# A change to a kernel

A Trainium2 kernel in Tile for eight cores. Each change is traced through the code before it is run; then its result is given, and at the end why.

## The inputs

From the reference program:

~~~python
kernel_name = 'mk_prb_d1_jaxref_r8_2f543c'
~~~

The reference program's inputs, by name, type and shape, before any split over the cores:

~~~text
L0_attn_hidden_states: bfloat16 [4, 512, 256]
L0_attn_Wq: bfloat16 [256, 4096]
L0_attn_Wk: bfloat16 [256, 512]
L0_attn_Wv: bfloat16 [256, 512]
L0_attn_Wo: bfloat16 [4096, 256]
L0_attn_q_norm_w: bfloat16 [128]
L0_attn_k_norm_w: bfloat16 [128]
L0_ffn_w_gating: bfloat16 [2, 256, 1024]
L0_ffn_w_linear: bfloat16 [1024, 256]
~~~

## The kernel

This version passes the check below.

~~~python
from contextlib import ExitStack
import ml_dtypes
import numpy as np
import concourse.tile as tile
from concourse import bass, mybir
from concourse.replica_groups import CoreAddress, get_dma_mask_from_physical, logical_to_physical_core_id
BF = mybir.dt.bfloat16
F32 = mybir.dt.float32
U16 = mybir.dt.uint16
I32 = mybir.dt.int32
ALU = mybir.AluOpType
ACTF = mybir.ActivationFunctionType
ET = mybir.EngineType
P = 128
NT = 4
EPS_LN = 1e-5
EPS_RMS = 1e-6
NARM = 256
GROUP = [list(range(8))]
LAG = 3
DEN_MAX = 1e20
def input_shard_spec():
    b = ("core_a", "core_b")
    return {
        "L0_attn_hidden_states": (b, None, None),
        "L0_attn_Wq": (None, "hbm"),
        "L0_attn_Wk": (None, "hbm"),
        "L0_attn_Wv": (None, "hbm"),
        "L0_attn_Wo": ("hbm", None),
        "L0_ffn_w_gating": (None, None, "hbm"),
        "L0_ffn_w_linear": ("hbm", None),
    }
def _rope():
    inv = (1.0 / 1000000.0 ** (np.arange(0, 128, 2, dtype=np.float32) / 128)).astype(np.float32)
    f = np.outer(np.arange(512, dtype=np.float32), inv).astype(np.float32)
    e = np.concatenate([f, f], -1).T
    s = np.sin(e)
    s[:64] *= -1
    return np.ascontiguousarray(np.stack([np.cos(e), s], 1).astype(ml_dtypes.bfloat16))
def _to_rank0(arm, rank):
    base = arm.logical - arm.logical % 8
    dst = logical_to_physical_core_id(base, arm.node_id_4)
    src = logical_to_physical_core_id(base + rank, arm.node_id_4)
    to = CoreAddress.from_physical(dst)
    return to.pnc, to.rid, get_dma_mask_from_physical(src, dst)
def kernel(tc: tile.TileContext, ins: dict, outs: list) -> None:
    nc = tc.nc
    out = outs[0]
    hid = ins["L0_attn_hidden_states"]
    V, S, G, T, SP = nc.vector, nc.scalar, nc.gpsimd, nc.tensor, nc.sync
    with ExitStack() as ctx:
        cctx = ExitStack()
        cst = ctx.enter_context(tc.tile_pool(name="cst", bufs=1))
        wk = ctx.enter_context(tc.tile_pool(name="wk", bufs=2))
        psQ = ctx.enter_context(tc.tile_pool(name="psQ", bufs=2, space=bass.MemoryType.PSUM))
        psB = ctx.enter_context(tc.tile_pool(name="psB", bufs=1, space=bass.MemoryType.PSUM))
        psS = ctx.enter_context(tc.tile_pool(name="psS", bufs=2, space=bass.MemoryType.PSUM))
        psO = ctx.enter_context(tc.tile_pool(name="psO", bufs=1, space=bass.MemoryType.PSUM))
        psT = ctx.enter_context(tc.tile_pool(name="psT", bufs=1, space=bass.MemoryType.PSUM))
        def c(shape, dt, name):
            return cst.tile(shape, dt, name=name)
        x_sb = c([P, NT, 256], BF, "x_sb")
        wk_sb = c([P, 2, 256], BF, "wk_sb")
        wv_sb = c([P, 2, 256], BF, "wv_sb")
        rp = c([P, 2, 512], BF, "rp")
        wrow = c([1, 2, 256], BF, "wrow")
        one = c([1, 1], BF, "one")
        wq_sb = c([P, 2, 2048], BF, "wq_sb")
        wg_sb = c([P, 4, 512], BF, "wg_sb")
        wl_sb = c([P, 4, 256], BF, "wl_sb")
        wo_sb = c([P, 16, 256], BF, "wo_sb")
        ident = c([P, P], BF, "ident")
        swp = c([P, P], BF, "swp")
        inv128 = c([P, 1], BF, "inv128")
        wf = c([P, 4], F32, "wf")
        epsc = c([P, 2], F32, "epsc")
        tabs = [c([P, 2, 512], BF, "tab0"), c([P, 2, 512], BF, "tab1")]
        xn32 = c([P, NT, 256], F32, "xn32")
        xnb = c([P, NT, 256], BF, "xnb")
        xm = c([P, NT, 256], BF, "xm")
        xq = c([P, NT, 256], BF, "xq")
        xT = c([P, 2, 512], BF, "xT")
        xqT = c([P, 2, 512], BF, "xqT")
        kf = c([P, 2, 512], BF, "kf")
        rk = c([P, 2, 4], F32, "rk")
        v1 = c([P, NT, 2, 130], BF, "v1")
        wgq = c([P, 4, 512], BF, "wgq")
        wgm = c([P, 4, 512], BF, "wgm")
        wlq = c([P, 1024], BF, "wlq")
        wlm = c([P, 1024], BF, "wlm")
        gl = c([P, 4, 512], BF, "gl")
        ab = c([P, 4, 512], BF, "ab")
        am = c([P, 4, 512], BF, "am")
        act = c([P, 4, 512], BF, "act")
        oT = c([P, 16, 512], BF, "oT")
        qfs = c([P, 16, 512], BF, "qfs")
        kfn = c([P, 2, 512], BF, "kfn")
        ok = c([P, 4], F32, "ok")
        okb = c([P, 1], BF, "okb")
        flag = c([1, 16], F32, "flag")
        flags = c([1, 8, 16], F32, "flags")
        flagi = c([1, 1], I32, "flagi")
        mine_all = c([P, NT, 256], BF, "mine_all")
        recs = c([P, 16, 4], F32, "recs")
        mines = {qt: c([P, 256], BF, f"mine{qt}") for qt in range(NT)}
        recvs = {qt: c([P, 8, 256], BF, f"recv{qt}") for qt in range(NT)}
        rope = nc.inline_tensor(_rope(), name="rope_table")
        def v3(a):
            return a.rearrange("p (j n) -> p j n", j=4)
        units = [dict(kind="k", g=g) for g in range(2)]
        for qt in range(NT - 1, -1, -1):
            for u4 in range(4):
                units.append(dict(kind="q", qt=qt, u4=u4, g=u4 // 2))
        NU = len(units)
        def get(i):
            return units[i] if 0 <= i < NU else None
        def pe_proj(u):
            ps = u["ps"] = psQ.tile([P, 512], F32, name="qps", tag="qps")
            if u["kind"] == "k":
                for k in range(2):
                    T.matmul(ps[:], wk_sb[:, k, u["g"] * P : (u["g"] + 1) * P], xT[:, k, :], start=(k == 0), stop=(k == 1))
            else:
                qt = u["qt"]
                for j in range(4):
                    h = u["u4"] * 4 + j
                    for k in range(2):
                        T.matmul(ps[:, j * P : (j + 1) * P], wq_sb[:, k, h * P : (h + 1) * P], xT[:, k, qt * P : (qt + 1) * P], start=(k == 0), stop=(k == 1))
        def act_evac(u):
            u["qb"] = wk.tile([P, 512], BF, name="qb", bufs=5)
            u["sq"] = wk.tile([P, 512], BF, name="sq", bufs=3)
            u["qs"] = wk.tile([P, 512], BF, name="qs", bufs=5)
            S.copy(out=u["qb"][:], in_=u["ps"][:])
            if u["kind"] == "q":
                S.activation(out=u["sq"][:], in_=u["ps"][:], func=ACTF.Square)
            else:
                G.tensor_tensor(out=u["sq"][:], in0=u["qb"][:], in1=u["qb"][:], op=ALU.mult)
            if u.get("pe_swap"):
                return
            SP.dma_start(out=u["qs"][0:64, :], in_=u["qb"][64:128, :])
            SP.dma_start(out=u["qs"][64:128, :], in_=u["qb"][0:64, :])
        def tab_of(u, i):
            if u["kind"] == "k":
                return v3(tabs[1][:, i, :])
            return tabs[0][:, i, u["qt"] * P : (u["qt"] + 1) * P].unsqueeze(1).to_broadcast([P, 4, P])
        def pe_swap(u):
            u["qs"] = psS.tile([P, 512], F32, name="qsp", tag="s")
            T.matmul(u["qs"][:], swp[:], u["qb"][:], start=True, stop=True)
        def pe_ssq(u):
            pool, tag = (psB, "ss") if u["kind"] == "q" else (psT, "tp")
            u["ss"] = pool.tile([P, 512], F32, name="ss" + u["kind"], tag=tag)
            for j in range(4):
                T.matmul(u["ss"][:, j : j + 1], u["sq"][:, j * P : (j + 1) * P], inv128[:], start=True, stop=True)
        def act_rsqrt(u):
            ln = wk.tile([P, 4], F32, name="ln")
            S.activation(out=ln[:], in_=u["ss"][:, 0:4], func=ACTF.Ln, bias=epsc[:, 0:1])
            if u["kind"] == "k":
                dst = rk[:, u["g"], :]
            else:
                u["rq"] = wk.tile([P, 4], BF, name="rq")
                dst = u["rq"][:]
            S.activation(out=dst, in_=ln[:], func=ACTF.Exp, scale=-0.5)
        def pe_bcast(u):
            for j in range(4):
                T.matmul(u["ss"][:, j * P : (j + 1) * P], u["rq"][:, j : j + 1].to_broadcast([P, P]), ident[:], start=True, stop=True)
        def dve_t(u):
            u["t"] = wk.tile([P, 512], BF, name="rt", bufs=4)
            V.tensor_tensor(out=v3(u["t"][:]), in0=v3(u["qb"][:]), in1=tab_of(u, 0), op=ALU.mult)
        def pool_u(u, eng=None):
            u["u"] = wk.tile([P, 512], BF, name="ru", bufs=4)
            (eng or G).tensor_tensor(out=v3(u["u"][:]), in0=v3(u["qs"][:]), in1=tab_of(u, 1), op=ALU.mult)
        def dve_fin(u, mid=None):
            if u["kind"] == "k":
                V.tensor_tensor(out=kf[:, u["g"], :], in0=u["t"][:], in1=u["u"][:], op=ALU.add)
                return
            V.tensor_tensor(out=u["t"][:], in0=u["t"][:], in1=u["u"][:], op=ALU.add)
            if mid:
                mid()
            u["qf"] = qfs[:, u["qt"] * 4 + u["u4"], :]
            V.tensor_tensor(out=u["qf"], in0=u["t"][:], in1=u["ss"][:], op=ALU.mult)
        def pe_s(u, kt):
            s = psS.tile([P, 512], F32, name="s", tag="s")
            u.setdefault("s", {})[kt] = s
            T.matmul(s[:], kf[:, u["g"], kt * P : (kt + 1) * P], u["qf"], start=True, stop=True)
        def act_exp(u, kt):
            pt = wk.tile([P, 512], BF, name=f"pt{kt}", tag=f"pt{kt}", bufs=3)
            u.setdefault("pt", {})[kt] = pt
            S.activation(out=pt[:], in_=u["s"][kt][:], func=ACTF.Exp, scale=rk[:, u["g"], kt : kt + 1])
        def pool_mask(u):
            pt = u["pt"][u["qt"]]
            G.affine_select(out=pt[:], in_=pt[:], compare_op=ALU.is_ge, fill=0.0, base=0, pattern=[[0, 4], [1, P]], channel_multiplier=-1)
        def pe_pv(u, b):
            if b == 0:
                u["o"] = psO.tile([P, 2, 512], F32, name="o", tag="o")
            qt = u["qt"]
            kts = kt_order(qt)[1:] + [qt]
            for j in (2 * b, 2 * b + 1):
                for i, kt in enumerate(kts):
                    T.matmul(u["o"][:, b, (j % 2) * 129 : (j % 2) * 129 + 129], u["pt"][kt][:, j * P : (j + 1) * P], v1[:, kt, u["g"], 0:129], start=(i == 0), stop=(i == qt))
        def kt_order(qt):
            return [qt] + list(range(qt))
        def dve_norm(u, mid=None):
            ov = u["o"][:, :, 0:258].rearrange("p b (j e) -> p b j e", j=2)
            rec = recs[:, u["qt"] * 4 + u["u4"], :].rearrange("p (b j o) -> p b j o", b=2, o=1)
            V.reciprocal(out=rec, in_=ov[:, :, :, 128:129])
            if mid:
                mid()
            u["on"] = wk.tile([P, 512], BF, name="on", bufs=3)
            V.tensor_tensor(out=u["on"][:].rearrange("p (b j d) -> p b j d", b=2, j=2), in0=ov[:, :, :, 0:128], in1=rec.to_broadcast([P, 2, 2, 128]), op=ALU.mult)
        def pe_tr(u):
            u["tp"] = psT.tile([P, 4, P], BF, name="tpo", tag="tp")
            for j in range(4):
                T.transpose(u["tp"][:, j, :], u["on"][:, j * P : (j + 1) * P], ident[:])
        def dve_ot(u):
            V.tensor_copy(out=oT[:, u["u4"] * 4 : u["u4"] * 4 + 4, u["qt"] * P : (u["qt"] + 1) * P], in_=u["tp"][:])
        def y_mm(y, qt, ffn_part, heads, start, stop):
            jobs = [(act[:, m, qt * P : (qt + 1) * P], wlq[:, m * 256 : (m + 1) * 256]) for m in range(4)] if ffn_part else []
            jobs += [(oT[:, h, qt * P : (qt + 1) * P], wo_sb[:, h, :]) for h in heads]
            for i, (l, r) in enumerate(jobs):
                T.matmul(y, l, r, start=start and i == 0, stop=stop and i == len(jobs) - 1)
        def y_evac(y, qt, first=True):
            if first:
                V.scalar_tensor_tensor(out=mines[qt][:], in0=x_sb[:, qt, :], scalar=0.5, in1=y, op0=ALU.mult, op1=ALU.add)
            else:
                V.tensor_tensor(out=mines[qt][:], in0=mines[qt][:], in1=y, op=ALU.add)
        def y_out(qt, ffn_part=True, heads=range(16), first=True):
            y = psT.tile([P, 256], F32, name="y", tag="tp")
            y_mm(y[:], qt, ffn_part, heads, True, True)
            y_evac(y[:], qt, first)
        def e4m3_m(m, src):
            V.tensor_scalar(m.bitcast(U16), src.bitcast(U16), 0x7F80, None, ALU.bitwise_and)
            V.tensor_scalar(m, m, 2.0**-6, 24.0, ALU.max, ALU.mult)
        def e4m3_r(dst, src, m):
            V.tensor_tensor(out=dst, in0=src, in1=m, op=ALU.add)
            V.tensor_tensor(out=dst, in0=dst, in1=m, op=ALU.subtract)
        bgq, pbgq = [], []
        def quant2(pairs, pool_sub):
            for dst, src, eb, m in pairs:
                bgq.append(lambda m=m, eb=eb: V.tensor_scalar(m.bitcast(U16), eb.bitcast(U16), 0x7F80, None, ALU.bitwise_and))
            for dst, src, eb, m in pairs:
                bgq.append(lambda m=m: V.tensor_scalar(m, m, 2.0**-6, 24.0, ALU.max, ALU.mult))
            for dst, src, eb, m in pairs:
                bgq.append(lambda dst=dst, src=src, m=m: V.tensor_tensor(out=dst, in0=src, in1=m, op=ALU.add))
                if pool_sub:
                    bgq[-1].then_pool = lambda dst=dst, m=m: G.tensor_tensor(out=dst, in0=dst, in1=m, op=ALU.subtract)
            for dst, src, eb, m in pairs:
                if not pool_sub:
                    bgq.append(lambda dst=dst, src=src, m=m: V.tensor_tensor(out=dst, in0=dst, in1=m, op=ALU.subtract))
        def pop(k=1):
            for _ in range(k):
                if bgq:
                    f = bgq.pop(0)
                    f()
                    if hasattr(f, "then_pool"):
                        pbgq.append(f.then_pool)
        def xq_tr():
            tp = psT.tile([P, NT, 2, P], BF, name="tpq", tag="tp")
            for t in range(NT):
                for k in range(2):
                    T.transpose(tp[:, t, k, :], xq[:, t, k * P : (k + 1) * P], ident[:])
            V.tensor_copy(out=xqT[:].rearrange("p k (t q) -> p t k q", t=NT), in_=tp[:])
        def ffn():
            S.preload_act_table_set("gelu_apprx_tanh_and_others")
            go = psO.tile([P, 2, 512], F32, name="go", tag="o")
            for mp in range(2):
                for mm in range(2):
                    m = mp * 2 + mm
                    gp = psS.tile([P, 512], F32, name="gp", tag="s")[:] if mp == 0 else go[:, mm, :]
                    for k in range(2):
                        T.matmul(gp, wgq[:, k, m * P : (m + 1) * P], xqT[:, k, :], start=(k == 0), stop=(k == 1))
                    S.activation(out=gl[:, m, :], in_=gp, func=ACTF.Gelu_apprx_tanh)
                for mm in range(2):
                    m = mp * 2 + mm
                    up = psQ.tile([P, 512], F32, name="up", tag="qps")
                    for k in range(2):
                        T.matmul(up[:], wgq[:, 2 + k, m * P : (m + 1) * P], xqT[:, k, :], start=(k == 0), stop=(k == 1))
                    V.tensor_tensor(out=ab[:, m, :], in0=gl[:, m, :], in1=up[:], op=ALU.mult)
            S.preload_act_table_set("natural_log_exp_and_others")
        def send(qt):
            for arm in tc.SwitchCoreId([ET.Pool], n=NARM):
                rank = arm.logical % 8
                if rank:
                    pnc, rid, mask = _to_rank0(arm, rank)
                    cc.remote_dma(recvs[qt][:, rank, :], mines[qt][:], remote_sem=cc.sems[qt], pid=pnc, routing_id=rid, dma_engine_mask=mask)
                else:
                    total = sum(_to_rank0(arm, r)[2].bit_count() for r in range(1, 8))
                    cc.wait_entry_barrier(synchronizes=[recvs[qt][:]])
                    cc.wait_inc(cc.sems[qt], total, acquire=[recvs[qt][:]])
        def check_dens():
            V.tensor_reduce(out=ok[:, 0:1], in_=recs[:].rearrange("p u j -> p (u j)"), op=ALU.max, axis=mybir.AxisListType.X)
            V.tensor_reduce(out=ok[:, 1:2], in_=recs[:].rearrange("p u j -> p (u j)"), op=ALU.min, axis=mybir.AxisListType.X)
            V.tensor_scalar(ok[:, 2:3], ok[:, 0:1], DEN_MAX, None, ALU.is_le)
            V.scalar_tensor_tensor(out=okb[:], in0=ok[:, 1:2], scalar=1.0 / DEN_MAX, in1=ok[:, 2:3], op0=ALU.is_ge, op1=ALU.mult)
            fp = psS.tile([P, 512], F32, name="fp", tag="s")
            T.matmul(fp[0:1, 0:1], okb[:], inv128[:], start=True, stop=True)
            V.tensor_scalar(flag[:], fp[0:1, 0:1].to_broadcast([1, 16]), -128.0, 128.0, ALU.mult, ALU.add)
            cc.remote_dma_broadcast_einops(flags[:], flag[:], remote_sem=cc.sems[NT], repeat="R p f -> S p R f")
        def final(qt, rc, own=True):
            rv = rc[qt][:].rearrange("p (b two) f -> p b two f", two=2)
            fin = wk.tile([P, 4, 256], BF, name="fin")
            if own:
                V.tensor_tensor(out=fin[:, 0, :], in0=mines[qt][:], in1=rc[qt][:, 1, :], op=ALU.add)
                V.tensor_tensor(out=fin[:, 1:4, :], in0=rv[:, 1:4, 0, :], in1=rv[:, 1:4, 1, :], op=ALU.add)
            else:
                V.tensor_tensor(out=fin[:], in0=rv[:, :, 0, :], in1=rv[:, :, 1, :], op=ALU.add)
            SP.dma_start(out=out[:, qt * P : (qt + 1) * P, :].rearrange("b p f -> p b f"), in_=fin[:])
        def fallback():
            for g in range(2):
                rkb = wk.tile([P, 4], BF, name="rkb")
                V.tensor_copy(out=rkb[:], in_=rk[:, g, :])
                bc = psB.tile([P, 512], F32, name="bc", tag="ss")
                for j in range(4):
                    T.matmul(bc[:, j * P : (j + 1) * P], rkb[:, j : j + 1].to_broadcast([P, P]), ident[:], start=True, stop=True)
                V.tensor_tensor(out=kfn[:, g, :], in0=kf[:, g, :], in1=bc[:], op=ALU.mult)
            qff = qfs[:].rearrange("p u n -> p (u n)")
            with tc.For_i(0, 8) as hh:
                for qt in range(NT):
                    for g in range(2):
                        nk = (qt + 1) * P
                        s = psS.tile([P, 512], F32, name="sfb", tag="s")
                        T.matmul(s[:, 0:nk], qff[:, bass.ds(hh * P + (qt * 2048 + g * 1024), P)], kfn[:, g, 0:nk], start=True, stop=True)
                        sf = wk.tile([P, 512], F32, name="sf")
                        V.tensor_copy(out=sf[:, 0:nk], in_=s[:, 0:nk])
                        G.affine_select(out=sf[:, nk - P : nk], in_=sf[:, nk - P : nk], compare_op=ALU.is_ge, fill=-3.0e38, base=0, pattern=[[-1, P]], channel_multiplier=1)
                        nm = wk.tile([P, 2], F32, name="nm")
                        V.tensor_reduce(out=nm[:, 0:1], in_=sf[:, 0:nk], op=ALU.max, axis=mybir.AxisListType.X)
                        V.tensor_scalar(nm[:, 1:2], nm[:, 0:1], -1.0, None, ALU.mult)
                        p = wk.tile([P, 512], BF, name="pfb")
                        S.activation(out=p[:, 0:nk], in_=sf[:, 0:nk], func=ACTF.Exp, bias=nm[:, 1:2])
                        tp = psT.tile([P, 4, P], BF, name="tfb", tag="tp")
                        for kt in range(qt + 1):
                            T.transpose(tp[:, kt, :], p[:, kt * P : (kt + 1) * P], ident[:])
                        pt = wk.tile([P, 4, P], BF, name="ptf")
                        V.tensor_copy(out=pt[:, 0 : qt + 1, :], in_=tp[:, 0 : qt + 1, :])
                        o = psO.tile([P, 2, 512], F32, name="ofb", tag="o")
                        for kt in range(qt + 1):
                            T.matmul(o[:, 0, 0:129], pt[:, kt, :], v1[:, kt, g, 0:129], start=(kt == 0), stop=(kt == qt))
                        rec = wk.tile([P, 1], F32, name="recf")
                        V.reciprocal(out=rec[:], in_=o[:, 0, 128:129])
                        on = wk.tile([P, P], BF, name="onf")
                        V.tensor_scalar(on[:], o[:, 0, 0:128], rec[:], None, ALU.mult)
                        to = psT.tile([P, P], BF, name="tof", tag="tp")
                        T.transpose(to[:], on[:], ident[:])
                        V.tensor_copy(out=oT[:, bass.ds(hh + g * 8, 1), qt * P : (qt + 1) * P], in_=to[:].unsqueeze(1))
            with tc.For_i(0, NT) as qi:
                y = psT.tile([P, 256], F32, name="yfb", tag="tp")
                for m in range(4):
                    T.matmul(y[:], act[:, m, bass.ds(qi * P, P)], wlq[:, m * 256 : (m + 1) * 256], start=(m == 0), stop=False)
                for h in range(16):
                    T.matmul(y[:], oT[:, h, bass.ds(qi * P, P)], wo_sb[:, h, :], start=False, stop=(h == 15))
                V.scalar_tensor_tensor(out=mine_all[:, bass.ds(qi, 1), :], in0=x_sb[:, bass.ds(qi, 1), :], scalar=0.5, in1=y[:].unsqueeze(1), op0=ALU.mult, op1=ALU.add)
            with tc.collective(replica_groups=GROUP, shared_outs=[recvs[q][:] for q in range(NT)], sems=NT) as cf:
                for qt in range(NT):
                    cf.remote_dma_broadcast_einops(recvs[qt][:], mine_all[:, qt, :], remote_sem=cf.sems[qt], repeat="R p f -> S p R f")
                for qt in range(NT):
                    cf.wait_inc(cf.sems[qt], 16, acquire=[recvs[qt][:]])
            for qt in range(NT):
                final(qt, recvs, own=False)
        with tc.manual_schedule(engines={ET.PE, ET.Activation, ET.DVE, ET.Pool, ET.SP}):
            xv = hid[0].rearrange("(t p) f -> p t f", p=P)
            wqv = ins["L0_attn_Wq"][:, :].rearrange("(c p) n -> p c n", p=P)
            SP.dma_start(out=x_sb[:, 0:2, :], in_=xv[:, 0:2, :])
            S.dma_start(out=x_sb[:, 2:4, :], in_=xv[:, 2:4, :])
            SP.dma_start(out=wk_sb[:], in_=ins["L0_attn_Wk"][:, :].rearrange("(c p) n -> p c n", p=P))
            for i, nm in enumerate(("L0_attn_q_norm_w", "L0_attn_k_norm_w")):
                w = ins[nm][:].rearrange("(o r d) -> o r d", o=1, r=1).to_broadcast([1, 2, P])
                S.dma_start(out=wrow[:, i, :].rearrange("o (r d) -> o r d", r=2), in_=w)
            S.preload_act_table_set("natural_log_exp_and_others")
            SP.dma_start(out=rp[:], in_=rope[:, :, :])
            for u4 in range(4):
                SP.dma_start(out=wq_sb[:, :, u4 * 512 : (u4 + 1) * 512], in_=wqv[:, :, u4 * 512 : (u4 + 1) * 512])
                if u4 == 0:
                    SP.dma_start(out=wv_sb[:], in_=ins["L0_attn_Wv"][:, :].rearrange("(c p) n -> p c n", p=P))
                if u4 == 1:
                    SP.dma_start(out=wg_sb[:], in_=ins["L0_ffn_w_gating"][:, :, :].rearrange("g (c p) n -> p (g c) n", p=P))
            V.memset(epsc[:, 0:1], EPS_RMS)
            V.memset(epsc[:, 1:2], EPS_LN)
            V.memset(one[:], 1.0)
            G.memset(ident[:], 0.0)
            G.affine_select(out=ident[:], in_=ident[:], compare_op=ALU.not_equal, fill=1.0, base=0, pattern=[[-1, P]], channel_multiplier=1)
            G.memset(inv128[:], 1.0 / 128.0)
            G.memset(v1[:, :, :, 128:130], 1.0)
            G.dma_start(out=wl_sb[:], in_=ins["L0_ffn_w_linear"][:, :].rearrange("(c p) n -> p c n", p=P))
            G.dma_start(out=wo_sb[:], in_=ins["L0_attn_Wo"][:, :].rearrange("(h p) n -> p h n", p=P))
            V.tensor_copy(out=swp[:, 0:64], in_=ident[:, 64:128])
            V.tensor_copy(out=swp[:, 64:128], in_=ident[:, 0:64])
            mv = c([P, NT, 2], F32, "mv")
            rs = c([P, NT], F32, "rs")
            rl = c([P, NT], F32, "rl")
            nmr = c([P, NT], F32, "nmr")
            sts = [wk.tile([P, 6], F32, name="st", bufs=4) for t in range(NT)]
            for t in range(NT):
                V.bn_stats(out=sts[t][:], in_=x_sb[:, t, :])
            for t in range(NT):
                V.bn_aggr(out=mv[:, t, :], in_=sts[t][:])
            S.activation(out=rl[:], in_=mv[:, :, 1], func=ACTF.Ln, bias=epsc[:, 1:2])
            S.activation(out=rs[:], in_=rl[:], func=ACTF.Exp, scale=-0.5)
            wps = psT.tile([P, 512], F32, name="wps", tag="tp")
            for i in range(2):
                for j in range(2):
                    T.matmul(wps[:, 2 * i + j : 2 * i + j + 1], wrow[:, i, 64 * j : 64 * j + P], one[:], start=True, stop=True)
            V.tensor_copy(out=wf[:, 0:2], in_=wps[:, 0:2])
            V.tensor_scalar(wf[:, 2:4], wps[:, 2:4], 128.0**-0.5, None, ALU.mult)
            V.scalar_tensor_tensor(out=nmr[:], in0=mv[:, :, 0], scalar=-1.0, in1=rs[:], op0=ALU.mult, op1=ALU.mult)
            for t in range(NT):
                V.tensor_scalar(xnb[:, t, :], x_sb[:, t, :], rs[:, t : t + 1], nmr[:, t : t + 1], ALU.mult, ALU.add)
            for j in range(2):
                S.activation(out=tabs[1][:, j, :], in_=rp[:, j, :], func=ACTF.Copy, scale=wf[:, 2 + j : 3 + j])
                G.tensor_scalar(tabs[0][:, j, :], rp[:, j, :], wf[:, j : j + 1], None, ALU.mult)
            for t, (pool, tag) in enumerate(((psT, "tp"), (psS, "s"), (psS, "s"), (psB, "ss"))):
                tp = pool.tile([P, 2, P], BF, name="tpx", tag=tag)
                for k in range(2):
                    T.transpose(tp[:, k, :], xnb[:, t, k * P : (k + 1) * P], ident[:])
                if t % 2 == 0:
                    V.tensor_copy(out=xT[:, :, t * P : (t + 1) * P], in_=tp[:])
                else:
                    S.copy(out=xT[:, :, t * P : (t + 1) * P], in_=tp[:])
            K0, K1, Q0, Q1, Q2 = units[:5]
            K0["pe_swap"] = Q0["pe_swap"] = True
            pe_proj(K0)
            pe_proj(Q0)
            act_evac(K0)
            act_evac(Q0)
            pe_swap(K0)
            dve_t(K0)
            pool_u(K0, V)
            dve_fin(K0)
            pe_proj(Q1)
            pe_swap(Q0)
            pe_ssq(Q0)
            act_rsqrt(Q0)
            dve_t(Q0)
            pool_u(Q0, V)
            pe_bcast(Q0)
            dve_fin(Q0)
            pe_ssq(K0)
            act_rsqrt(K0)
            act_evac(Q1)
            dve_t(Q1)
            vp = psO.tile([P, 2, 512], F32, name="vp", tag="o")
            for kt in range(4):
                for k in range(2):
                    T.matmul(vp[:, kt // 2, (kt % 2) * 256 : (kt % 2) * 256 + 256], xT[:, k, kt * P : (kt + 1) * P], wv_sb[:, k, :], start=(k == 0), stop=(k == 1))
            pe_proj(K1)
            pe_ssq(Q1)
            pe_proj(Q2)
            act_evac(K1)
            act_evac(Q2)
            for half in range(2):
                V.tensor_copy(out=v1[:, half * 2 : half * 2 + 2, :, 0:128], in_=vp[:, half, :].rearrange("p (t g d) -> p t g d", t=2, g=2))
            dve_t(K1)
            dve_t(Q2)
            def k1_rest():
                pool_u(K1, V)
                dve_fin(K1)
            def xn_f32(t):
                G.tensor_scalar(xn32[:, t, :], x_sb[:, t, :], rs[:, t : t + 1], nmr[:, t : t + 1], ALU.mult, ALU.add)
            for i in (0, 2):
                quant2([(xq[:, t, :], xn32[:, t, :], xnb[:, t, :], xm[:, t, :]) for t in (i, i + 1)], False)
            for i in (0, 2):
                quant2([(wgq[:, t, :], wg_sb[:, t, :], wg_sb[:, t, :], wgm[:, t, :]) for t in (i, i + 1)], True)
            wlf = wl_sb[:].rearrange("p a n -> p (a n)")
            halves = [slice(0, 512), slice(512, 1024)]
            XQ_AT, FFN_AT = 5, 7
            y_at = {
                6: [lambda: y_out(3, ffn_part=False)],
                10: [lambda: y_out(2, ffn_part=False)],
                13: [lambda: y_out(3, heads=(), first=False), lambda: y_out(2, heads=(), first=False)],
                14: [lambda: y_out(1)],
            }
            send_at = {14: [3, 2], 16: [1]}
            quota = {1: 4, 2: 4, 3: 4, 4: 4, 5: 4, 6: 4, 7: 4, 8: 5, 9: 5, 10: 5, 11: 5, 12: 5}
            NQ = NU - 2
            cc = None
            for n in range(NQ + 2):
                u = get(n + 2) if n < NQ else None
                uA = get(n + 2 + LAG) if n + 2 + LAG < NU else None
                uR = get(n + 4) if n + 4 < NU else None
                uB = get(n + 3) if n + 3 < NU else None
                uD = get(n + 1) if n + 1 >= 2 and n + 1 < NU else None
                uE = get(n) if n >= 2 and n < NU else None
                q = quota.get(n, 0)
                if n == 12:
                    cc = cctx.enter_context(tc.collective(replica_groups=GROUP, shared_outs=[r[:] for r in (*recvs.values(), flags)], sems=NT + 1))
                if n == 0:
                    pool_u(uB)
                if uB:
                    act_rsqrt(uB)
                kts = kt_order(u["qt"]) if u else []
                for kt in kts[:2]:
                    pe_s(u, kt)
                    act_exp(u, kt)
                    if kt == u["qt"]:
                        pool_mask(u)
                if uR:
                    pool_u(uR)
                if n < 4:
                    xn_f32(n)
                while pbgq:
                    pbgq.pop(0)()
                if 8 <= n < 12:
                    G.memset(recvs[n - 8][:].rearrange("p r f -> p (r f)").bitcast(F32), 0.0)
                if uA:
                    pe_proj(uA)
                    act_evac(uA)
                if n == 0:
                    pe_ssq(K1)
                    act_rsqrt(K1)
                if uB:
                    pe_bcast(uB)
                    dve_fin(uB, pop if q > 0 else None)
                    if q > 1:
                        pop()
                if uA:
                    dve_t(uA)
                for kt in kts[2:3]:
                    pe_s(u, kt)
                    act_exp(u, kt)
                if uD:
                    pe_pv(uD, 0)
                if uE:
                    pe_tr(uE)
                    dve_ot(uE)
                for kt in kts[3:]:
                    pe_s(u, kt)
                    act_exp(u, kt)
                if n == 0:
                    k1_rest()
                if uD:
                    pe_pv(uD, 1)
                    dve_norm(uD, pop if q > 2 else None)
                pop(max(0, q - 3))
                if uR:
                    pe_ssq(uR)
                if n == XQ_AT:
                    xq_tr()
                if n == FFN_AT:
                    pop(len(bgq))
                    while pbgq:
                        pbgq.pop(0)()
                    ffn()
                    quant2([(act[:, m, :], ab[:, m, :], ab[:, m, :], am[:, m, :]) for m in range(2)], False)
                    quant2([(act[:, m, :], ab[:, m, :], ab[:, m, :], am[:, m, :]) for m in range(2, 4)], False)
                    quant2([(wlq[:, h], wlf[:, h], wlf[:, h], wlm[:, h]) for h in halves], False)
                for f in y_at.get(n, []):
                    f()
                if n == 17:
                    final(3, recvs)
                    final(2, recvs)
                if n in send_at:
                    for qt in send_at[n]:
                        send(qt)
                if n == NQ:
                    yl = psQ.tile([P, 512], F32, name="yl", tag="qps")
                    y_mm(yl[:, 0:256], 0, True, range(12), True, False)
            check_dens()
            y_mm(yl[:, 0:256], 0, False, range(12, 16), False, True)
            y_evac(yl[:, 0:256], 0)
            send(0)
            for qt in (1, 0):
                final(qt, recvs)
            cc.wait_inc(cc.sems[NT], 16, acquire=[flags[:]])
            V.tensor_reduce(out=flagi[:], in_=flags[:].rearrange("o r f -> o (r f)"), op=ALU.max, axis=mybir.AxisListType.X)
        cctx.close()
        bad = nc.values_load(flagi[0:1, 0:1], min_val=0, max_val=P)
        with tc.If(bad > 0):
            fallback()
~~~

## The check

Each version is built for the chip and then run in the instruction-level simulator with its race detector on. The run must end, and the outputs must be finite and agree with the reference within bounds. A version can fail by a data race, a semaphore race, a deadlock, NaN or inf, wrong values, a read of memory that it has not written, or a refusal by the build. The simulator fills memory that was never written with NaN and refuses most reads of bytes that still belong to an earlier tile. Tile gives a tile its slot at its first write; tiles of one tag take their slots in the order in which the code first writes them, while other ready work may be reordered; a deadlock over slots is found when the kernel is built.

## Change 1, to the kernel above

~~~diff
--- before.py
+++ after.py
@@ -64,6 +64,7 @@
         wv_sb = c([P, 2, 256], BF, "wv_sb")
         rp = c([P, 2, 512], BF, "rp")
         wrow = c([1, 2, 256], BF, "wrow")
+        warm = c([P, 512], BF, "warm")
         one = c([1, 1], BF, "one")
         wq_sb = c([P, 2, 2048], BF, "wq_sb")
         wg_sb = c([P, 4, 512], BF, "wg_sb")
@@ -126,11 +127,11 @@
                     for k in range(2):
                         T.matmul(ps[:, j * P : (j + 1) * P], wq_sb[:, k, h * P : (h + 1) * P], xT[:, k, qt * P : (qt + 1) * P], start=(k == 0), stop=(k == 1))
         def act_evac(u):
-            u["qb"] = wk.tile([P, 512], BF, name="qb", bufs=5)
-            u["sq"] = wk.tile([P, 512], BF, name="sq", bufs=3)
-            u["qs"] = wk.tile([P, 512], BF, name="qs", bufs=5)
+            u["qb"] = wk.tile([P, 512], BF, name="qb", bufs=7)
+            u["sq"] = wk.tile([P, 512], BF, name="sq", bufs=4)
+            u["qs"] = wk.tile([P, 512], BF, name="qs", bufs=6)
             S.copy(out=u["qb"][:], in_=u["ps"][:])
-            if u["kind"] == "q":
+            if not u.get("pool_sq"):
                 S.activation(out=u["sq"][:], in_=u["ps"][:], func=ACTF.Square)
             else:
                 G.tensor_tensor(out=u["sq"][:], in0=u["qb"][:], in1=u["qb"][:], op=ALU.mult)
@@ -138,6 +139,12 @@
                 return
             SP.dma_start(out=u["qs"][0:64, :], in_=u["qb"][64:128, :])
             SP.dma_start(out=u["qs"][64:128, :], in_=u["qb"][0:64, :])
+        def tile_qb(u):
+            u["qb"] = wk.tile([P, 512], BF, name="qb", bufs=7)
+            return u["qb"][:]
+        def tile_sq(u):
+            u["sq"] = wk.tile([P, 512], BF, name="sq", bufs=4)
+            return u["sq"][:]
         def tab_of(u, i):
             if u["kind"] == "k":
                 return v3(tabs[1][:, i, :])
@@ -145,14 +152,16 @@
         def pe_swap(u):
             u["qs"] = psS.tile([P, 512], F32, name="qsp", tag="s")
             T.matmul(u["qs"][:], swp[:], u["qb"][:], start=True, stop=True)
-        def pe_ssq(u):
-            pool, tag = (psB, "ss") if u["kind"] == "q" else (psT, "tp")
-            u["ss"] = pool.tile([P, 512], F32, name="ss" + u["kind"], tag=tag)
+        def pe_ssq(u, host=None):
+            if host is None:
+                pool, tag = (psB, "ss") if u["kind"] == "q" else (psT, "tp")
+                host = pool.tile([P, 512], F32, name="ssx", tag=tag)[:]
+            u["sc"] = host[:, 300:304]
             for j in range(4):
-                T.matmul(u["ss"][:, j : j + 1], u["sq"][:, j * P : (j + 1) * P], inv128[:], start=True, stop=True)
+                T.matmul(u["sc"][:, j : j + 1], u["sq"][:, j * P : (j + 1) * P], inv128[:], start=True, stop=True)
         def act_rsqrt(u):
             ln = wk.tile([P, 4], F32, name="ln")
-            S.activation(out=ln[:], in_=u["ss"][:, 0:4], func=ACTF.Ln, bias=epsc[:, 0:1])
+            S.activation(out=ln[:], in_=u["sc"], func=ACTF.Ln, bias=epsc[:, 0:1])
             if u["kind"] == "k":
                 dst = rk[:, u["g"], :]
             else:
@@ -160,11 +169,12 @@
                 dst = u["rq"][:]
             S.activation(out=dst, in_=ln[:], func=ACTF.Exp, scale=-0.5)
         def pe_bcast(u):
+            u["ss"] = psB.tile([P, 512], F32, name="ss", tag="ss")
             for j in range(4):
                 T.matmul(u["ss"][:, j * P : (j + 1) * P], u["rq"][:, j : j + 1].to_broadcast([P, P]), ident[:], start=True, stop=True)
-        def dve_t(u):
-            u["t"] = wk.tile([P, 512], BF, name="rt", bufs=4)
-            V.tensor_tensor(out=v3(u["t"][:]), in0=v3(u["qb"][:]), in1=tab_of(u, 0), op=ALU.mult)
+        def dve_t(u, eng=None):
+            u["t"] = wk.tile([P, 512], BF, name="rt", bufs=6)
+            (eng or V).tensor_tensor(out=v3(u["t"][:]), in0=v3(u["qb"][:]), in1=tab_of(u, 0), op=ALU.mult)
         def pool_u(u, eng=None):
             u["u"] = wk.tile([P, 512], BF, name="ru", bufs=4)
             (eng or G).tensor_tensor(out=v3(u["u"][:]), in0=v3(u["qs"][:]), in1=tab_of(u, 1), op=ALU.mult)
@@ -180,11 +190,13 @@
         def pe_s(u, kt):
             s = psS.tile([P, 512], F32, name="s", tag="s")
             u.setdefault("s", {})[kt] = s
-            T.matmul(s[:], kf[:, u["g"], kt * P : (kt + 1) * P], u["qf"], start=True, stop=True)
+            ks = kfn if u.get("kn") else kf
+            T.matmul(s[:], ks[:, u["g"], kt * P : (kt + 1) * P], u["qf"], start=True, stop=True)
         def act_exp(u, kt):
             pt = wk.tile([P, 512], BF, name=f"pt{kt}", tag=f"pt{kt}", bufs=3)
             u.setdefault("pt", {})[kt] = pt
-            S.activation(out=pt[:], in_=u["s"][kt][:], func=ACTF.Exp, scale=rk[:, u["g"], kt : kt + 1])
+            sc = {} if u.get("kn") else dict(scale=rk[:, u["g"], kt : kt + 1])
+            S.activation(out=pt[:], in_=u["s"][kt][:], func=ACTF.Exp, **sc)
         def pool_mask(u):
             pt = u["pt"][u["qt"]]
             G.affine_select(out=pt[:], in_=pt[:], compare_op=ALU.is_ge, fill=0.0, base=0, pattern=[[0, 4], [1, P]], channel_multiplier=-1)
@@ -210,8 +222,8 @@
             u["tp"] = psT.tile([P, 4, P], BF, name="tpo", tag="tp")
             for j in range(4):
                 T.transpose(u["tp"][:, j, :], u["on"][:, j * P : (j + 1) * P], ident[:])
-        def dve_ot(u):
-            V.tensor_copy(out=oT[:, u["u4"] * 4 : u["u4"] * 4 + 4, u["qt"] * P : (u["qt"] + 1) * P], in_=u["tp"][:])
+        def dve_ot(u, act=False):
+            (S.copy if act else V.tensor_copy)(out=oT[:, u["u4"] * 4 : u["u4"] * 4 + 4, u["qt"] * P : (u["qt"] + 1) * P], in_=u["tp"][:])
         def y_mm(y, qt, ffn_part, heads, start, stop):
             jobs = [(act[:, m, qt * P : (qt + 1) * P], wlq[:, m * 256 : (m + 1) * 256]) for m in range(4)] if ffn_part else []
             jobs += [(oT[:, h, qt * P : (qt + 1) * P], wo_sb[:, h, :]) for h in heads]
@@ -223,7 +235,7 @@
             else:
                 V.tensor_tensor(out=mines[qt][:], in0=mines[qt][:], in1=y, op=ALU.add)
         def y_out(qt, ffn_part=True, heads=range(16), first=True):
-            y = psT.tile([P, 256], F32, name="y", tag="tp")
+            y = psQ.tile([P, 256], F32, name="y", tag="qps")
             y_mm(y[:], qt, ffn_part, heads, True, True)
             y_evac(y[:], qt, first)
         def e4m3_m(m, src):
@@ -303,14 +315,14 @@
             else:
                 V.tensor_tensor(out=fin[:], in0=rv[:, :, 0, :], in1=rv[:, :, 1, :], op=ALU.add)
             SP.dma_start(out=out[:, qt * P : (qt + 1) * P, :].rearrange("b p f -> p b f"), in_=fin[:])
+        def k_norm(g):
+            rkb = wk.tile([P, 4], BF, name="rkb")
+            V.tensor_copy(out=rkb[:], in_=rk[:, g, :])
+            bc = psB.tile([P, 512], F32, name="bc", tag="ss")
+            for j in range(4):
+                T.matmul(bc[:, j * P : (j + 1) * P], rkb[:, j : j + 1].to_broadcast([P, P]), ident[:], start=True, stop=True)
+            V.tensor_tensor(out=kfn[:, g, :], in0=kf[:, g, :], in1=bc[:], op=ALU.mult)
         def fallback():
-            for g in range(2):
-                rkb = wk.tile([P, 4], BF, name="rkb")
-                V.tensor_copy(out=rkb[:], in_=rk[:, g, :])
-                bc = psB.tile([P, 512], F32, name="bc", tag="ss")
-                for j in range(4):
-                    T.matmul(bc[:, j * P : (j + 1) * P], rkb[:, j : j + 1].to_broadcast([P, P]), ident[:], start=True, stop=True)
-                V.tensor_tensor(out=kfn[:, g, :], in0=kf[:, g, :], in1=bc[:], op=ALU.mult)
             qff = qfs[:].rearrange("p u n -> p (u n)")
             with tc.For_i(0, 8) as hh:
                 for qt in range(NT):
@@ -359,12 +371,12 @@
             xv = hid[0].rearrange("(t p) f -> p t f", p=P)
             wqv = ins["L0_attn_Wq"][:, :].rearrange("(c p) n -> p c n", p=P)
             SP.dma_start(out=x_sb[:, 0:2, :], in_=xv[:, 0:2, :])
-            S.dma_start(out=x_sb[:, 2:4, :], in_=xv[:, 2:4, :])
-            SP.dma_start(out=wk_sb[:], in_=ins["L0_attn_Wk"][:, :].rearrange("(c p) n -> p c n", p=P))
-            for i, nm in enumerate(("L0_attn_q_norm_w", "L0_attn_k_norm_w")):
+            for i, nm in ((1, "L0_attn_k_norm_w"), (0, "L0_attn_q_norm_w")):
                 w = ins[nm][:].rearrange("(o r d) -> o r d", o=1, r=1).to_broadcast([1, 2, P])
                 S.dma_start(out=wrow[:, i, :].rearrange("o (r d) -> o r d", r=2), in_=w)
+            SP.dma_start(out=x_sb[:, 2:4, :], in_=xv[:, 2:4, :])
             S.preload_act_table_set("natural_log_exp_and_others")
+            SP.dma_start(out=wk_sb[:], in_=ins["L0_attn_Wk"][:, :].rearrange("(c p) n -> p c n", p=P))
             SP.dma_start(out=rp[:], in_=rope[:, :, :])
             for u4 in range(4):
                 SP.dma_start(out=wq_sb[:, :, u4 * 512 : (u4 + 1) * 512], in_=wqv[:, :, u4 * 512 : (u4 + 1) * 512])
@@ -375,18 +387,24 @@
             V.memset(epsc[:, 0:1], EPS_RMS)
             V.memset(epsc[:, 1:2], EPS_LN)
             V.memset(one[:], 1.0)
+            V.memset(warm[:], 0.0)
             G.memset(ident[:], 0.0)
             G.affine_select(out=ident[:], in_=ident[:], compare_op=ALU.not_equal, fill=1.0, base=0, pattern=[[-1, P]], channel_multiplier=1)
             G.memset(inv128[:], 1.0 / 128.0)
             G.memset(v1[:, :, :, 128:130], 1.0)
+            for qt in range(2):
+                G.memset(recvs[qt][:].rearrange("p r f -> p (r f)").bitcast(F32), 0.0)
             G.dma_start(out=wl_sb[:], in_=ins["L0_ffn_w_linear"][:, :].rearrange("(c p) n -> p c n", p=P))
             G.dma_start(out=wo_sb[:], in_=ins["L0_attn_Wo"][:, :].rearrange("(h p) n -> p h n", p=P))
             V.tensor_copy(out=swp[:, 0:64], in_=ident[:, 64:128])
             V.tensor_copy(out=swp[:, 64:128], in_=ident[:, 0:64])
+            def warm_up(k):
+                wps = psO.tile([P, 2, 512], F32, name="wup", tag="o")
+                for i in range(k):
+                    T.matmul(wps[:, i % 2, :], warm[:, 0:P], warm[:], start=True, stop=True)
             mv = c([P, NT, 2], F32, "mv")
             rs = c([P, NT], F32, "rs")
             rl = c([P, NT], F32, "rl")
-            nmr = c([P, NT], F32, "nmr")
             sts = [wk.tile([P, 6], F32, name="st", bufs=4) for t in range(NT)]
             for t in range(NT):
                 V.bn_stats(out=sts[t][:], in_=x_sb[:, t, :])
@@ -394,48 +412,59 @@
                 V.bn_aggr(out=mv[:, t, :], in_=sts[t][:])
             S.activation(out=rl[:], in_=mv[:, :, 1], func=ACTF.Ln, bias=epsc[:, 1:2])
             S.activation(out=rs[:], in_=rl[:], func=ACTF.Exp, scale=-0.5)
+            warm_up(12)
             wps = psT.tile([P, 512], F32, name="wps", tag="tp")
-            for i in range(2):
+            for i in (1, 0):
                 for j in range(2):
                     T.matmul(wps[:, 2 * i + j : 2 * i + j + 1], wrow[:, i, 64 * j : 64 * j + P], one[:], start=True, stop=True)
-            V.tensor_copy(out=wf[:, 0:2], in_=wps[:, 0:2])
-            V.tensor_scalar(wf[:, 2:4], wps[:, 2:4], 128.0**-0.5, None, ALU.mult)
-            V.scalar_tensor_tensor(out=nmr[:], in0=mv[:, :, 0], scalar=-1.0, in1=rs[:], op0=ALU.mult, op1=ALU.mult)
             for t in range(NT):
-                V.tensor_scalar(xnb[:, t, :], x_sb[:, t, :], rs[:, t : t + 1], nmr[:, t : t + 1], ALU.mult, ALU.add)
-            for j in range(2):
-                S.activation(out=tabs[1][:, j, :], in_=rp[:, j, :], func=ACTF.Copy, scale=wf[:, 2 + j : 3 + j])
-                G.tensor_scalar(tabs[0][:, j, :], rp[:, j, :], wf[:, j : j + 1], None, ALU.mult)
+                V.tensor_scalar(xnb[:, t, :], x_sb[:, t, :], mv[:, t, 0:1], rs[:, t : t + 1], ALU.subtract, ALU.mult)
+                if t == 1:
+                    V.tensor_scalar(wf[:, 2:4], wps[:, 2:4], 128.0**-0.5, None, ALU.mult)
+                    V.tensor_copy(out=wf[:, 0:2], in_=wps[:, 0:2])
             for t, (pool, tag) in enumerate(((psT, "tp"), (psS, "s"), (psS, "s"), (psB, "ss"))):
                 tp = pool.tile([P, 2, P], BF, name="tpx", tag=tag)
                 for k in range(2):
                     T.transpose(tp[:, k, :], xnb[:, t, k * P : (k + 1) * P], ident[:])
-                if t % 2 == 0:
+                if t % 2:
                     V.tensor_copy(out=xT[:, :, t * P : (t + 1) * P], in_=tp[:])
                 else:
                     S.copy(out=xT[:, :, t * P : (t + 1) * P], in_=tp[:])
+            for j in range(2):
+                S.activation(out=tabs[1][:, j, :], in_=rp[:, j, :], func=ACTF.Copy, scale=wf[:, 2 + j : 3 + j])
+            def tabq(cs):
+                for j in range(2):
+                    G.tensor_scalar(tabs[0][:, j, cs], rp[:, j, cs], wf[:, j : j + 1], None, ALU.mult)
+            tabq(slice(384, 512))
             K0, K1, Q0, Q1, Q2 = units[:5]
             K0["pe_swap"] = Q0["pe_swap"] = True
+            K1["pool_sq"] = True
+            for u in units[5:9]:
+                u["pool_sq"] = True
+            for u in units[4:]:
+                u["kn"] = True
             pe_proj(K0)
             pe_proj(Q0)
-            act_evac(K0)
-            act_evac(Q0)
+            S.copy(out=tile_qb(K0), in_=K0["ps"][:])
+            S.copy(out=tile_qb(Q0), in_=Q0["ps"][:])
+            S.activation(out=tile_sq(Q0), in_=Q0["ps"][:], func=ACTF.Square)
             pe_swap(K0)
-            dve_t(K0)
+            dve_t(K0, G)
             pool_u(K0, V)
-            dve_fin(K0)
-            pe_proj(Q1)
             pe_swap(Q0)
             pe_ssq(Q0)
             act_rsqrt(Q0)
+            S.activation(out=tile_sq(K0), in_=K0["ps"][:], func=ACTF.Square)
+            pe_proj(Q1)
             dve_t(Q0)
+            dve_fin(K0)
             pool_u(Q0, V)
             pe_bcast(Q0)
             dve_fin(Q0)
             pe_ssq(K0)
             act_rsqrt(K0)
             act_evac(Q1)
-            dve_t(Q1)
+            tabq(slice(0, 384))
             vp = psO.tile([P, 2, 512], F32, name="vp", tag="o")
             for kt in range(4):
                 for k in range(2):
@@ -445,6 +474,7 @@
             pe_proj(Q2)
             act_evac(K1)
             act_evac(Q2)
+            dve_t(Q1)
             for half in range(2):
                 V.tensor_copy(out=v1[:, half * 2 : half * 2 + 2, :, 0:128], in_=vp[:, half, :].rearrange("p (t g d) -> p t g d", t=2, g=2))
             dve_t(K1)
@@ -453,27 +483,27 @@
                 pool_u(K1, V)
                 dve_fin(K1)
             def xn_f32(t):
-                G.tensor_scalar(xn32[:, t, :], x_sb[:, t, :], rs[:, t : t + 1], nmr[:, t : t + 1], ALU.mult, ALU.add)
-            for i in (0, 2):
-                quant2([(xq[:, t, :], xn32[:, t, :], xnb[:, t, :], xm[:, t, :]) for t in (i, i + 1)], False)
+                G.tensor_scalar(xn32[:, t, :], x_sb[:, t, :], mv[:, t, 0:1], rs[:, t : t + 1], ALU.subtract, ALU.mult)
+            xbg = lambda: [quant2([(xq[:, t, :], xn32[:, t, :], xnb[:, t, :], xm[:, t, :]) for t in (i, i + 1)], False) for i in (0, 2)]
             for i in (0, 2):
                 quant2([(wgq[:, t, :], wg_sb[:, t, :], wg_sb[:, t, :], wgm[:, t, :]) for t in (i, i + 1)], True)
+            xbg()
             wlf = wl_sb[:].rearrange("p a n -> p (a n)")
             halves = [slice(0, 512), slice(512, 1024)]
-            XQ_AT, FFN_AT = 5, 7
+            XQ_AT, FFN_AT = 8, 8
             y_at = {
                 6: [lambda: y_out(3, ffn_part=False)],
                 10: [lambda: y_out(2, ffn_part=False)],
-                13: [lambda: y_out(3, heads=(), first=False), lambda: y_out(2, heads=(), first=False)],
-                14: [lambda: y_out(1)],
+                13: [lambda: y_out(3, heads=(), first=False)],
+                14: [lambda: y_out(2, heads=(), first=False), lambda: y_out(1)],
             }
             send_at = {14: [3, 2], 16: [1]}
-            quota = {1: 4, 2: 4, 3: 4, 4: 4, 5: 4, 6: 4, 7: 4, 8: 5, 9: 5, 10: 5, 11: 5, 12: 5}
+            quota = {1: 3, 2: 4, 3: 4, 4: 4, 5: 4, 6: 5, 7: 5, 8: 4, 9: 5, 10: 5, 11: 5, 12: 5}
             NQ = NU - 2
             cc = None
             for n in range(NQ + 2):
                 u = get(n + 2) if n < NQ else None
-                uA = get(n + 2 + LAG) if n + 2 + LAG < NU else None
+                uAs = [get(i) for i in ([n + 5] if n < 4 else [9, 10] if n == 4 else [n + 6]) if i < NU]
                 uR = get(n + 4) if n + 4 < NU else None
                 uB = get(n + 3) if n + 3 < NU else None
                 uD = get(n + 1) if n + 1 >= 2 and n + 1 < NU else None
@@ -497,9 +527,9 @@
                     xn_f32(n)
                 while pbgq:
                     pbgq.pop(0)()
-                if 8 <= n < 12:
-                    G.memset(recvs[n - 8][:].rearrange("p r f -> p (r f)").bitcast(F32), 0.0)
-                if uA:
+                if 9 <= n < 11:
+                    G.memset(recvs[n - 7][:].rearrange("p r f -> p (r f)").bitcast(F32), 0.0)
+                for uA in uAs:
                     pe_proj(uA)
                     act_evac(uA)
                 if n == 0:
@@ -510,7 +540,7 @@
                     dve_fin(uB, pop if q > 0 else None)
                     if q > 1:
                         pop()
-                if uA:
+                for uA in uAs:
                     dve_t(uA)
                 for kt in kts[2:3]:
                     pe_s(u, kt)
@@ -519,18 +549,21 @@
                     pe_pv(uD, 0)
                 if uE:
                     pe_tr(uE)
-                    dve_ot(uE)
+                    dve_ot(uE, n >= 9)
                 for kt in kts[3:]:
                     pe_s(u, kt)
                     act_exp(u, kt)
                 if n == 0:
                     k1_rest()
+                if n == 1:
+                    k_norm(0)
+                    k_norm(1)
                 if uD:
                     pe_pv(uD, 1)
                     dve_norm(uD, pop if q > 2 else None)
                 pop(max(0, q - 3))
                 if uR:
-                    pe_ssq(uR)
+                    pe_ssq(uR, uD["o"][:, 0, :] if uD else None)
                 if n == XQ_AT:
                     xq_tr()
                 if n == FFN_AT:
~~~

### Trace

1. Hunks in order.
 - New `warm` [128,512] BF; `one` unchanged.
 - `act_evac`: `qb` 7 slots, `sq` 4, `qs` 6; the square goes to Pool only under `pool_sq`.
 - `tile_qb`, `tile_sq`: helpers on the same tags.
 - `pe_ssq(u, host)`: sums land in columns 300:304 of a host tile, kept as `u["sc"]`; `act_rsqrt` reads `u["sc"]`.
 - `pe_bcast`: takes its own `ss` tile in psB.
 - `dve_t`: engine argument, `rt` 6 slots.
 - `pe_s`/`act_exp`: `kfn` and no scale under `kn`.
 - `dve_ot`: may use ScalarE. `y_out`: moves from psT `tp` to psQ `qps`.
 - `k_norm` moved out of `fallback`.
 - Load order, `warm` memset, `recvs[0..1]` memset early, `warm_up(12)` in psO `o`, `nmr` removed, tables split by `tabq`.
 - Prologue: K0/Q0 evacuations spelled out, `dve_t(K0, G)`, `dve_t(Q1)` later.
 - Background order: weights, then x; `XQ_AT, FFN_AT = 8, 8`; new quota; y moves between trips 13 and 14.
 - Loop: `uAs`, later memsets, `k_norm` in trip 1, `pe_ssq(uR, uD["o"][:, 0, :] ...)`.

2. `warm` and `warm_up`. `V.memset(warm[:], 0.0)` writes all of it before any matmul reads it. Output `wps[:, i % 2, :]` is 512 fp32, exactly one bank. The tile is never read; its only accessors are matmuls, and `vp` takes the slot later on the same engine. It closes.

3. LayerNorm form. `(x - mv0) * rs` equals `x*rs - mean*rs`; both scalars are F32 [P,1] columns written by `bn_aggr` and the `Exp`. `xn_f32` uses the same pair on Pool, all in SBUF. `nmr` has no remaining reader in the diff.

4. Tables. `tabq(slice(384, 512))` covers qt = 3, which Q0 reads (units 2..5 have qt 3); `tabq(slice(0, 384))` follows before units 6 and up. `wf[:, 0:2]` is copied at t == 1, before `tabq`. `wps` columns 0..3 are written by i = 1, 0. Closed.

5. Is `dve_t(K0, G)` legal? It reads `qb` and `tabs[1]`, writes `rt`, all SBUF. `pool_u(K0, V)` reads the PSUM `qs` on VectorE. The Trainium skill's PSUM page bars GpSimd from PSUM, and no Pool operand here lies there. Pool squares read `qb`, also SBUF.

6. Slots of `sq`, `qb`, `rt`. Trip n evacuates unit n+6 once n ≥ 5; trip 4 does units 9 and 10; earlier trips do n+5. `sq` of unit i is read by `pe_ssq` in trip i-4. At trip 6 unit 12 is written while 10 and 11 are live: 3 of 4 slots. At trip 4, units 8, 9, 10 are live: 3. `rt` of unit i is freed by `dve_fin` in trip i-3, so units n+3 to n+6 give 4 of 6. `qb` is shorter-lived. No cycle here.

7. `k_norm` in trip 1 and `kn`. Units from index 4 read `kfn`; unit 4 is first scored in trip 2 (`get(n + 2)`). `k_norm(1)` reads `kf[:, 1]`, written by `k1_rest()` in trip 0, and `rk`, written by `act_rsqrt(K1)` in trip 0. Its `bc` in psB `ss` comes after trip 1's `dve_fin(uB)` has used `ss`, and Q2's `ssx` is read by trip 1's `act_rsqrt`. The fallback reads the same `kfn`. Good.

8. Quota against `xq_tr`. Weights queue 2 × 6 = 12 VectorE entries (subtractions go to Pool), x queues 2 × 8 = 16: total 28. Quota over trips 1..7 is 3+4+4+4+4+5+5 = 29, so all of `xq` is written before trip 8's transposes. `xn32` is ready after trip 3. Does the x part begin too soon? Twelve entries go by early trip 4, after all `xn_f32` calls. Closed.

9. `y_out` in psQ. `qps` has 2 slots; each y is evacuated within the call, and `yl` is first written in trip 16 after the last projections. Heads for qt 3 come from units 2..5, whose `dve_ot` runs in trips 2..5, before trip 6.

10. The hosted sums, as data. In trip n `pe_pv(uD, 0)` finishes its groups at columns 0:258 of bank 0, then `pe_ssq(uR, uD["o"][:, 0, :])` writes columns 300:304. The Trainium skill's PSUM page says `first_mm` clears bits over the bank, not data, so finished sums survive. `dve_norm` reads columns 0:258 before that write; Tile orders same-bank accesses of one tensor. Values are right.

11. The hosted sums, as lifetime. psO has `bufs=1`, and every `o`, `vp`, `wup` and `go` has tag `o`. The accessors of an `o` tile now include `act_rsqrt`'s `S.activation(out=ln[:], in_=u["sc"], ...)`, one trip later. In an ordinary trip, say n = 2: `uD` of trip 1 is unit 2, hosting unit 5; trip 2 opens with `act_rsqrt(uB)` with uB = unit 5, and only afterwards `pe_pv(unit 3, 0)` first writes the next `o`. The ScalarE read precedes; the slot frees.

12. Is there another writer of tag `o` between the sums and that read? Trip 8: uD = unit 9, uR = unit 12, so unit 12's sums go into unit 9's `o`. Later in the same trip `if n == FFN_AT:` calls `ffn()`, which makes `go = psO.tile([P, 2, 512], F32, name="go", tag="o")`. The reader of unit 12's `sc` is `act_rsqrt(uB)` in trip 9 (get(12)), which is after `ffn()`.

13. Follow the queues in trip 8. ScalarE: Gelu m = 0, 1 from psS, then Gelu m = 2 from `go[:, 0, :]`, Gelu m = 3, then in trip 9 the Ln reading `sc`. TensorE: `gp` for m = 0, 1, `up` for m = 0, 1, then the first matmul into `go[:, 0, :]`. That first write needs the only `o` slot, held by unit 9's tile until its last accessor, the trip-9 Ln. The Ln stands behind Gelu m = 2, which needs that matmul. This is a closed cycle.

14. Can reordering break it? The whole section sits in `tc.manual_schedule(engines={ET.PE, ET.Activation, ET.DVE, ET.Pool, ET.SP})`, which fixes the written order on both engines; the Trainium skill gives ScalarE as strict FIFO. Before the change the sums lived in psB `ss`, so trip 7's `go` followed only finished accessors.

15. Weighing. Steps 2 to 10 close. Step 13's cycle does not depend on timing: one slot, one reader behind its own waiter, met at trip 8 on every schedule and found when slots are assigned. The forecast is a deadlock over psO's `o` slot.

Verdict before the run: it deadlocks (chance of passing: 4 in 100).

### Result

The version deadlocked.

~~~text
concourse.bass_interp.DeadlockException: Deadlock detected!
Tile go_1126 (needed by I-1143, InstMatmult from kernel.py::281) is waiting for a slot of tag 'o' of pool 'psO' (bufs=1); all of that tag's slots are held by o_1089.
If the tiles on a line above must be live at the same time, raise bufs= for their tag or give some of them another tag.
Core 0, ins I-1144, InstMatmult from kernel.py::281 deadlocked waiting for instruction I-1143, InstMatmult from kernel.py::281 to start in instruction I-1144
Core 0, ins I-1145, InstActivation from kernel.py::282 deadlocked waiting for instruction I-1144, InstMatmult from kernel.py::281 to complete in instruction I-1145
Core 0, ins I-1146, InstMatmult from kernel.py::281 deadlocked waiting for instruction I-1145, InstActivation from kernel.py::282 to complete in instruction I-1146
Core 0, ins I-1146, InstMatmult from kernel.py::281 deadlocked waiting for instruction I-1144, InstMatmult from kernel.py::281 to start in instruction I-1146
Core 0, ins I-1147, InstMatmult from kernel.py::281 deadlocked waiting for instruction I-1145, InstActivation from kernel.py::282 to complete in instruction I-1147
Core 0, ins I-1148, InstActivation from kernel.py::282 deadlocked waiting for instruction I-1147, InstMatmult from kernel.py::281 to complete in instruction I-1148
Core 0, ins I-1148, InstActivation from kernel.py::282 deadlocked waiting for instruction I-1145, InstActivation from kernel.py::282 to start in instruction I-1148
Core 0, ins I-1150, InstMatmult from kernel.py::287 deadlocked waiting for instruction I-1147, InstMatmult from kernel.py::281 to start in instruction I-1150
Core 0, ins I-1151, InstMatmult from kernel.py::287 deadlocked waiting for instruction I-1150, Ins
~~~

## Trying a fix

Step 13 found it: `go_1126` waits at I-1143 for the slot held by `o_1089`, and Gelu I-1145 waits behind it. Trip 8's sums need another host. Moving `FFN_AT` to 8 also strands four of `ffn`'s 24 queued conversions, which trip 13 can pop before its `y_out`.

~~~diff
--- before.py
+++ after.py
@@ -499,5 +499,5 @@
             }
             send_at = {14: [3, 2], 16: [1]}
-            quota = {1: 3, 2: 4, 3: 4, 4: 4, 5: 4, 6: 5, 7: 5, 8: 4, 9: 5, 10: 5, 11: 5, 12: 5}
+            quota = {1: 3, 2: 4, 3: 4, 4: 4, 5: 4, 6: 5, 7: 5, 8: 4, 9: 5, 10: 5, 11: 5, 12: 5, 13: 4}
             NQ = NU - 2
             cc = None
@@ -564,5 +564,5 @@
                 pop(max(0, q - 3))
                 if uR:
-                    pe_ssq(uR, uD["o"][:, 0, :] if uD else None)
+                    pe_ssq(uR, uD["o"][:, 0, :] if uD and n != FFN_AT else None)
                 if n == XQ_AT:
                     xq_tr()
~~~

In trip 8 the sums go to psB `ss`, free after `dve_fin` of unit 11 and read before trip 9's `pe_bcast`; `go` then follows only `dve_norm`. Trips 9 to 12 pop 20 of 24 entries, so `wlq` would stay unwritten; four more pops in trip 13 precede its `y_out`. No PSUM bank is added. The remaining risk is a further fault that the deadlock hid. Chance of passing: 88 in 100.

The patched version passed the check.

The run confirms the pair of hunks together: the deadlock is gone and the values agree; it was not run on a chip. It does not prove the quota hunk, which no run tested alone. "`go` then follows only `dve_norm`" is too narrow: unit 9's value matmuls also precede `go`. The patch cures the fault, giving up hosting in `o` for one trip. The four pops could also be spread over trips 9 to 12.

## Why change 1 failed

Tile gives a tile its slot at its first write, and `psO` has `bufs=1`, so every access of one `o` must be able to finish before the next tile of the tag is written; the check's statement, the code and the message together decide the case. The kernel before the change kept the query sums in `psB`, so nothing in a later trip read `o`.

The second fault follows from the code, and no run showed it: a matmul's read of memory never written fails the check, and in the simulator such memory holds NaN. The queue is first in, first out, and its last four entries are the two additions and two subtractions that write `wlq`. Without them, trip 13's `y_out` reads all of `wlq` unwritten. Before the change, trips 8 to 12 offered 25 pops for the 24 entries.

On a chip. The build stops while the instructions are being ordered, so no program exists and nothing reaches a chip.

The trace in hindsight. The cause was reached: steps 11 to 13 found the one slot, the trip-9 reader and the Gelu ahead of it. Step 14's reliance on `manual_schedule` keeping written order was an inference; the result agrees with it. Step 6 miscounts: "units n+3 to n+6 give 4 of 6"; `dve_fin(uB)` precedes `dve_t(uA)`, so n+4 to n+6 are live, three. Step 15's "Steps 2 to 10 close" is false for the quota: step 8 counted only trips 1 to 7 and left out the refill after `ffn()`. The patched version supplies the missing pops in trip 13.

To carry over. When small results are parked in a tile of a one-slot tag, find the trip of their last reader and every other tile of that tag first written before it. It deadlocks where that reader stands behind something that waits for the new tile, in its engine's order or through data. When a consumer moves by a trip, recount the queued entries against the quota left after it.
